# A change to a kernel

A Trainium2 kernel in Tile for eight cores. Each change is traced through the code before it is run; then its result is given, and at the end why.

## The inputs

From the reference program:

~~~python
kernel_name = 'mk_adj_preln_d2_adj_r2_cf1ab8'
~~~

The reference program's inputs, by name, type and shape, before any split over the cores:

~~~text
x: bfloat16 [4096, 128]
adj: bfloat16 [4096, 4096]
L0_gnn_W: bfloat16 [128, 128]
L0_gnn_a: bfloat16 [256, 1]
L1_gnn_v_node_feats: bfloat16 [4096, 128]
L1_gnn_uv_W1: bfloat16 [128, 128]
L1_gnn_uv_b1: bfloat16 [128]
L1_gnn_uv_W2: bfloat16 [128, 128]
L1_gnn_uv_b2: bfloat16 [128]
L1_gnn_uv_W3: bfloat16 [128, 128]
L1_gnn_uv_b3: bfloat16 [128]
L1_gnn_vu_W1: bfloat16 [128, 128]
L1_gnn_vu_b1: bfloat16 [128]
L1_gnn_vu_W2: bfloat16 [128, 128]
L1_gnn_vu_b2: bfloat16 [128]
L1_gnn_vu_W3: bfloat16 [128, 128]
L1_gnn_vu_b3: bfloat16 [128]
~~~

## The kernel

This version passes the check below.

~~~python
from concourse import mybir
from concourse.masks import make_identity
BF = mybir.dt.bfloat16
F32 = mybir.dt.float32
I32 = mybir.dt.int32
ALU = mybir.AluOpType
ACT = mybir.ActivationFunctionType
AX = mybir.AxisListType
ET = mybir.EngineType
C8 = ("core_a", "core_b", "hbm")
G8 = [list(range(8))]
NEG = -9.0e15
TOP = 30.0
HIGH = 68.0
LOW = -76.0
def input_shard_spec():
    return {"adj": (C8, None), "x": (C8, None)}
def kernel(tc, ins, outs):
    nc = tc.nc
    adj, x, out = ins["adj"], ins["x"], outs[0]
    PE, DVE, SC, PL, SP = nc.tensor, nc.vector, nc.scalar, nc.gpsimd, nc.sync
    with tc.sbuf_pool(name="cst", bufs=1) as cst, tc.sbuf_pool(name="l0", bufs=1) as l0, \
            tc.sbuf_pool(name="rot", bufs=2) as rot:
        ms = tc.manual_schedule()
        ms.__enter__()
        xs = cst.tile([128, 4, 128], BF, name="xs")
        SP.dma_start(out=xs[:], in_=x[:, :].rearrange("(p b) f -> p b f", p=128))
        W = cst.tile([128, 128], BF, name="W")
        SC.dma_start(out=W[:], in_=ins["L0_gnn_W"][:, :])
        a2 = cst.tile([128, 2], BF, name="a2")
        SP.dma_start(out=a2[:], in_=ins["L0_gnn_a"][:, :].rearrange("(c p) o -> p (c o)", p=128))
        av = adj[:, :].rearrange("(p b) j -> p b j", p=128)
        chunks = [rot.tile([128, 4, 512], BF, name=f"ch{R}", tag="ch", bufs=4) for R in range(4)]
        def load_chunk(R):
            SP.dma_start(out=chunks[R][:], in_=av[:, :, R * 512:(R + 1) * 512])
        for R in range(4):
            load_chunk(R)
        wt = {}
        for pre in ("uv", "vu"):
            for i in (1, 2, 3):
                wt[pre, i] = (cst.tile([128, 128], BF, name=f"{pre}W{i}"),
                              cst.tile([128, 1] if i < 3 else [1, 128], BF, name=f"{pre}b{i}"))
        def load_weights():
            for pre in ("uv", "vu"):
                for i in (1, 2, 3):
                    t, tb = wt[pre, i]
                    if (pre, i) == ("uv", 1):
                        PL.memset(t[0:1, 0:1], 0.0)
                    SP.dma_start(out=t[:], in_=ins[f"L1_gnn_{pre}_W{i}"][:, :])
                    bsrc = ins[f"L1_gnn_{pre}_b{i}"]
                    SP.dma_start(out=tb[:], in_=bsrc[:].rearrange("(p o) -> p o", o=1) if i < 3 else bsrc[:].rearrange("(o f) -> o f", o=1))
        zeros = cst.tile([128, 512], BF, name="zeros")
        DVE.memset(zeros[:], 0.0)
        ones = cst.tile([1, 128], BF, name="ones")
        DVE.memset(ones[:], 1.0)
        tiny = cst.tile([1, 132], BF, name="tiny")
        DVE.memset(tiny[:], 0.0)
        DVE.memset(tiny[:, 128:129], 1e-37)
        onesc = cst.tile([128, 1], F32, name="onesc")
        DVE.memset(onesc[:], 1.0)
        warm = cst.tile([1, 128], BF, name="warm")
        SC.activation(warm[:], ones[:], ACT.Exp)
        mhalf = cst.tile([128, 4], F32, name="mhalf")
        DVE.memset(mhalf[:], -0.5)
        ident = cst.tile([128, 128], BF, name="ident")
        make_identity(nc, ident[:])
        ident32 = cst.tile([128, 128], F32, name="ident32")
        PL.tensor_copy(ident32[:], ident[:])
        nident32 = cst.tile([128, 128], F32, name="nident32")
        PL.tensor_scalar(nident32[:], ident[:], -1.0, None, op0=ALU.mult)
        onesr = cst.tile([1, 128], F32, name="onesr")
        PL.memset(onesr[:], 1.0)
        topr = cst.tile([1, 128], F32, name="topr")
        PL.memset(topr[:], TOP)
        AT = [l0.tile([128, 4, 512], BF, name=f"AT{R}") for R in range(8)]
        Mp = [rot.tile([128, 8, 512], BF, name=f"M{R}", tag="M", bufs=4) for R in range(4)]
        M = [Mp[R // 2][:, (R % 2) * 4:(R % 2) * 4 + 4, :] for R in range(8)]
        x1 = [cst.tile([128, 128], F32, name=f"x1_{b}") for b in range(4)]
        hwA = l0.tile([128, 8, 4, 128], BF, name="hwA")
        hws = [l0.tile([128, 4, 128], BF, name=f"hws{R}") for R in range(8)]
        sA = l0.tile([128, 8, 4, 2], BF, name="sA")
        s2A = l0.tile([128, 8, 4, 2], BF, name="s2A")
        fA = l0.tile([128, 8, 3], F32, name="fA")
        onesb = cst.tile([128, 1], BF, name="onesb")
        DVE.memset(onesb[:], 1.0)
        eA = l0.tile([128, 8, 4], F32, name="eA")
        e2A = l0.tile([128, 8, 4, 2], F32, name="e2A")
        uA = [[l0.tile([128, 8, 128], BF, name=f"uA{r}_{t}") for t in range(4)] for r in range(5)]
        oA = [l0.tile([128, 8, 2, 128], BF, name=f"oA{t}") for t in range(2)]
        bufs = [sA, s2A, fA, hwA, eA, e2A] + [t for row in uA for t in row] + oA
        cm = tc.collective(replica_groups=G8, shared_outs=[t[:] for t in bufs], sems=38)
        cc = cm.__enter__()
        def ln_stats(src, n):
            st = rot.tile([128, n, 6], F32, name="st", tag="st")
            mv = rot.tile([128, n, 2], F32, name="mv", tag="mv")
            rs = rot.tile([128, n], F32, name="rs", tag="rs")
            for b in range(n):
                DVE.bn_stats(st[:, b, :], src[:, b, :])
                DVE.bn_aggr(mv[:, b, :], st[:, b, :])
            PL.tensor_scalar(rs[:], mv[:, :, 1], 1e-5, None, op0=ALU.add)
            PL.tensor_tensor(out=rs[:], in0=rs[:], in1=mhalf[:, 0:n], op=ALU.pow)
            return mv, rs
        with tc.psum_pool(name="pe", bufs=1) as pse, tc.psum_pool(name="pt", bufs=4) as pst, \
                tc.psum_pool(name="pm", bufs=2) as psm:
            epx = pse.tile([128, 160], F32, name="epx")
            ep, mx = epx[:, 0:32].rearrange("p (b c) -> p b c", c=8), epx[:, 32:160]
            wu = psm.tile([128, 512], F32, name="wu", tag="wu", bufs=1)
            def warmup(n):
                for i in range(n):
                    PE.matmul(wu[:], zeros[:, 0:128], zeros[:], start=True, stop=True)
            warmup(5)
            PE.matmul(epx[:], zeros[:, 0:128], zeros[:, 0:160], start=True, stop=False, skip_group_check=True)
            mv, rs = ln_stats(xs, 4)
            wT_ps = psm.tile([128, 128], BF, name="wTps", tag="m")
            PE.transpose(wT_ps[:], W[:], ident[:])
            wT = l0.tile([128, 128], BF, name="wT")
            SC.copy(wT[:], wT_ps[:])
            w12_ps = psm.tile([128, 2, 128], F32, name="w12ps", tag="m")
            warmup(1)
            for c in range(2):
                PE.matmul(w12_ps[:, c, :], a2[:, c:c + 1].to_broadcast([128, 128]), wT[:], start=True, stop=True)
            warmup(3)
            w12 = l0.tile([128, 2, 128], F32, name="w12")
            SC.copy(w12[:], w12_ps[:])
            r32 = l0.tile([128, 4, 128], F32, name="r32")
            for b in range(4):
                DVE.tensor_scalar(r32[:, b, :], xs[:, b, :], mv[:, b, 0:1], 0.0, op0=ALU.subtract, op1=ALU.max)
            def scores(c, name):
                s_r = l0.tile([128, 4], F32, name="sr" + name)
                for b in range(4):
                    jk = rot.tile([128, 128], F32, name="jk", tag="jk")
                    DVE.tensor_tensor_reduce(out=jk[:], in0=r32[:, b, :], in1=w12[:, c, :], scale=1.0, scalar=0.0,
                                             op0=ALU.mult, op1=ALU.add, accum_out=s_r[:, b:b + 1])
                sx = l0.tile([128, 4, 2], BF, name="sx" + name)
                s32 = l0.tile([128, 4], F32, name="s32" + name)
                DVE.tensor_tensor(out=s32[:], in0=s_r[:], in1=rs[:], op=ALU.mult)
                DVE.tensor_tensor(out=sx[:, :, 0], in0=s_r[:], in1=rs[:], op=ALU.mult)
                DVE.tensor_tensor(out=sx[:, :, 1], in0=s32[:], in1=sx[:, :, 0], op=ALU.subtract)
                return sx
            sx = scores(0, "1")
            inc = cc.remote_dma_broadcast_einops(sA[:], sx[:], remote_sem=cc.sems[0], repeat="R p b f -> S p R b f")
            cc.wait_inc(cc.sems[0], inc, acquire=[sA[:]])
            h = l0.tile([128, 4, 128], BF, name="h")
            for b in range(4):
                PL.tensor_scalar(h[:, b, :], r32[:, b, :], rs[:, b:b + 1], None, op0=ALU.mult)
            ng = l0.tile([128, 8], F32, name="ng")
            def neg_act(R):
                jn = rot.tile([128, 4, 512], BF, name="jn", tag="jn", bufs=1)
                SC.activation(jn[:], AT[R][:], ACT.Relu, scale=-1e30, accum_out=ng[:, R:R + 1])
            tpd = {}
            def trans_pe(R):
                tps = tpd[R] = []
                for t2 in range(2):
                    tp = pst.tile([128, 2, 512], BF, name="tp", tag="tp")
                    for tt in range(2):
                        t = t2 * 2 + tt
                        for b in range(4):
                            PE.transpose(tp[:, tt, b * 128:(b + 1) * 128], chunks[R][:, b, t:t + 509:4], ident[:])
                    tps.append(tp)
                if R < 4:
                    chunks.append(rot.tile([128, 4, 512], BF, name=f"ch{R + 4}", tag="ch", bufs=4))
                    if R == 0:
                        DVE.memset(chunks[4][0:1, 0, 0:2], 0.0)
                    load_chunk(R + 4)
            def trans_post(R):
                tps = tpd[R]
                lo, hi = slice(0, 2), slice(2, 4)
                SC.copy(AT[R][:, lo, :], tps[0][:])
                if R == 7:
                    DVE.tensor_scalar(M[R][:, hi, :], tps[1][:], 0.0, None, op0=ALU.is_gt)
                    SC.copy(AT[R][:, hi, :], tps[1][:])
                    DVE.tensor_scalar(M[R][:, lo, :], AT[R][:, lo, :], 0.0, None, op0=ALU.is_gt)
                    return
                if R > 0:
                    DVE.tensor_copy(AT[R][:, hi, :], tps[1][:])
                else:
                    SC.copy(AT[R][:, hi, :], tps[1][:])
                for sl in (lo, hi):
                    DVE.tensor_scalar(M[R][:, sl, :], AT[R][:, sl, :], 0.0, None, op0=ALU.is_gt)
            def trans(R):
                trans_pe(R)
                trans_post(R)
            def epass(R):
                for t in (0, 1, 2, 3) if R < 7 else (2, 3, 0, 1):
                    for b in range(4):
                        last = R == 7 and t == 1 and b == 3
                        PE.matmul(ep[:, b, 0:2], M[R][:, t, b * 128:(b + 1) * 128], sA[:, R, t, :], start=False, stop=last, skip_group_check=True)
            for R in range(4):
                trans(R)
            epass(0)
            hT_ps = psm.tile([128, 4, 128], BF, name="hTps", tag="m")
            for b in range(4):
                PE.transpose(hT_ps[:, b, :], h[:, b, :], ident[:])
            hT = l0.tile([128, 4, 128], BF, name="hT")
            SC.copy(hT[:], hT_ps[:])
            trans(4)
            hw_ps = psm.tile([128, 4, 128], F32, name="hwps", tag="m")
            for b in range(4):
                PE.matmul(hw_ps[:, b, :], hT[:, b, :], W[:], start=True, stop=True)
            hw = l0.tile([128, 4, 128], BF, name="hw")
            SC.copy(hw[:], hw_ps[:])
            inc = cc.remote_dma_broadcast_einops(hwA[:], hw[:], remote_sem=cc.sems[1], repeat="R p b f -> S p R b f")
            cc.wait_inc(cc.sems[1], inc, acquire=[hwA[:]])
            load_weights()
            epass(1)
            trans(5)
            epass(2)
            PE.matmul(mx, onesr[:], topr[:], start=False, stop=False, skip_group_check=True)
            trans(6)
            epass(3)
            trans(7)
            warmup(1)
            for R in range(4, 8):
                epass(R)
            e0 = l0.tile([128, 4], F32, name="e0")
            DVE.tensor_reduce(out=e0[:], in_=ep[:, :, 0:2], axis=AX.X, op=ALU.add)
            e1 = l0.tile([128, 4], F32, name="e1")
            DVE.scalar_tensor_tensor(e1[:], e0[:], 0.2, e0[:], op0=ALU.mult, op1=ALU.max)
            inc = cc.remote_dma_broadcast_einops(eA[:], e1[:], remote_sem=cc.sems[2], repeat="R p b -> S p R b")
            cc.wait_inc(cc.sems[2], inc, acquire=[eA[:]])
            warmup(2)
            pmax = l0.tile([128, 1], F32, name="pmax")
            DVE.tensor_reduce(out=pmax[:], in_=e1[:], axis=AX.X, op=ALU.max)
            PE.matmul(mx, pmax[:].to_broadcast([128, 128]), nident32[:], start=False, stop=True, skip_group_check=True)
            nsh = l0.tile([128, 1], F32, name="nsh")
            DVE.tensor_reduce(out=nsh[:], in_=mx, axis=AX.X, op=ALU.min)
            warmup(4)
        with tc.psum_pool(name="px", bufs=1) as psx, tc.psum_pool(name="pq", bufs=3) as psq:
            fw = {p: {} for p in ("uv", "vu")}
            G = [psx.tile([128, 132], F32, name=f"G{b}", tag=f"X{b}") for b in range(4)]
            for b in range(4):
                PE.matmul(G[b][:], ones[:], tiny[:], start=True, stop=False, skip_group_check=True)
            w32 = l0.tile([128, 8, 4], F32, name="w32")
            SC.activation(w32[:], eA[:], ACT.Exp, bias=nsh[:])
            w = l0.tile([128, 8, 4], BF, name="w")
            def hw_scale(k):
                R, t = k // 4, k % 4
                (DVE if k < 20 else PL).tensor_scalar(hws[R][:, t, :], hwA[:, R, t, :], w32[:, R, t:t + 1], None, op0=ALU.mult)
            for k in list(range(8)) + list(range(20, 32)):
                hw_scale(k)
            DVE.tensor_copy(w[:], w32[:])
            zf = l0.tile([128, 3], F32, name="zf")
            pm = l0.tile([128, 2], F32, name="pm")
            def ev(name, shape, dt, ps, scale=None):
                t = cst.tile(shape, dt, name=name)
                if scale is None:
                    DVE.tensor_copy(t[:], ps[:])
                else:
                    DVE.tensor_scalar(t[:], ps[:], scale, None, op0=ALU.mult)
                return t
            def p_tr(p, i):
                ps = psq.tile([128, 128], BF, name="trps", tag="q")
                PE.transpose(ps[:], wt[p, i][0][:], ident[:])
                fw[p][f"W{i}T"] = ev(f"{p}W{i}T", [128, 128], BF, ps)
            def p_mm(p, key, lhsT, rhs, shape, dt=BF):
                ps = psq.tile(shape, F32, name="mmps", tag="q")
                PE.matmul(ps[:], lhsT, rhs, start=True, stop=True)
                fw[p][key] = ev(p + key, shape, dt, ps, 0.01)
            def p_c2(p):
                f = fw[p]
                p_mm(p, "c2a", wt[p, 2][0][:], wt[p, 1][1][:], [128, 1], F32)
                c2 = cst.tile([128, 1], F32, name=p + "c2")
                DVE.tensor_tensor(out=c2[:], in0=f["c2a"][:], in1=wt[p, 2][1][:], op=ALU.add)
                f["c2b"] = cst.tile([128, 1], BF, name=p + "c2b")
                DVE.tensor_copy(f["c2b"][:], c2[:])
                f["b1s"] = cst.tile([128, 1], F32, name=p + "b1s")
                DVE.tensor_scalar(f["b1s"][:], wt[p, 1][1][:], 0.99, None, op0=ALU.mult)
                f["c2s"] = cst.tile([128, 1], F32, name=p + "c2s")
                DVE.tensor_scalar(f["c2s"][:], c2[:], 0.99, None, op0=ALU.mult)
            def p_c3(p):
                f = fw[p]
                p_mm(p, "c3a", f["c2b"][:].to_broadcast([128, 128]), wt[p, 3][0][:], [128, 128], F32)
                b3_ps = psq.tile([128, 128], F32, name="b3ps", tag="q")
                PE.matmul(b3_ps[:], ones[:], wt[p, 3][1][:], start=True, stop=True)
                f["c3"] = cst.tile([128, 128], F32, name=p + "c3")
                DVE.tensor_tensor(out=f["c3"][:], in0=b3_ps[:], in1=f["c3a"][:], op=ALU.add)
            prep = [lambda p=p, i=i: p_tr(p, i) for p in ("uv", "vu") for i in (1, 2)]
            for p in ("uv", "vu"):
                prep.append(lambda p=p: p_mm(p, "W12", fw[p]["W1T"][:], wt[p, 2][0][:], [128, 128]))
                prep.append(lambda p=p: p_mm(p, "W23", fw[p]["W2T"][:], wt[p, 3][0][:], [128, 128]))
                prep.append(lambda p=p: p_c2(p))
            for p in ("uv", "vu"):
                prep.append(lambda p=p: p_mm(p, "W123", fw[p]["W1T"][:], fw[p]["W23"][:], [128, 128]))
                prep.append(lambda p=p: p_c3(p))
            incs = {}
            def send(r, b, src):
                incs[r, b] = cc.remote_dma_broadcast_einops(uA[r][b][:], src[:], remote_sem=cc.sems[4 + 4 * r + b], repeat="R p f -> S p R f")
            def arrive(r, b):
                cc.wait_inc(cc.sems[4 + 4 * r + b], incs[r, b], acquire=[uA[r][b][:]])
            tl = {}
            def tail_a(b):
                rz = rot.tile([128, 1], F32, name="rz", tag="rz")
                mv = rot.tile([128, 2], F32, name="mvt", tag="mvt")
                st = rot.tile([128, 6], F32, name="stt", tag="stt")
                rst = rot.tile([128, 1], F32, name="rst", tag="rst")
                rl = rot.tile([128, 128], F32, name="rl", tag="rl")
                DVE.reciprocal(rz[:], G[b][:, 128:129])
                DVE.scalar_tensor_tensor(x1[b][:], G[b][:, 0:128], rz[:], xs[:, b, :], op0=ALU.mult, op1=ALU.add)
                DVE.bn_stats(st[:], x1[b][:])
                DVE.bn_aggr(mv[:], st[:])
                DVE.tensor_scalar(rst[:], mv[:, 1:2], 1e-5, None, op0=ALU.add)
                PL.tensor_tensor(out=rst[:], in0=rst[:], in1=mhalf[:, 0:1], op=ALU.pow)
                DVE.tensor_scalar(rl[:], x1[b][:], mv[:, 0:1], 0.0, op0=ALU.subtract, op1=ALU.max)
                tl[b] = rl, rst
            def tail_s(b, tag):
                rl, rst = tl[b]
                u = rot.tile([128, 128], BF, name="u0", tag=f"{tag}{b}")
                DVE.tensor_scalar(u[:], rl[:], rst[:], None, op0=ALU.mult)
                return u
            gi, zq, step = 0, [], 0
            def gmm(k, b):
                R, t = k // 4, k % 4
                bl = slice(b * 128, (b + 1) * 128)
                PE.matmul(G[b][:, 0:128], AT[R][:, t, bl], hws[R][:, t, :], start=False, stop=k == 31, skip_group_check=True)
                zq.append((k, b))
            def zmm(n):
                while zq and n > 0:
                    n -= 1
                    k, b = zq.pop(0)
                    R, t = k // 4, k % 4
                    PE.matmul(G[b][:, 128:129], M[R][:, t, b * 128:(b + 1) * 128], w[:, R, t:t + 1], start=False, stop=k == 31, skip_group_check=True)
            for R in range(8):
                neg_act(R)
            nk = 8
            for k in range(16):
                for b in range(4):
                    gmm(k, b)
                    if k >= 6:
                        zmm(1)
                while nk < min(20, 2 * k + 10):
                    hw_scale(nk)
                    nk += 1
                if k >= 3 and prep:
                    prep.pop(0)()
            while prep:
                prep.pop(0)()
            DVE.tensor_reduce(out=pm[:, 0:1], in_=eA[:], axis=AX.XY, op=ALU.max)
            DVE.tensor_reduce(out=pm[:, 1:2], in_=eA[:], axis=AX.XY, op=ALU.min)
            DVE.tensor_scalar(zf[:, 0:1], pm[:, 0:1], nsh[:], HIGH, op0=ALU.add, op1=ALU.is_gt)
            DVE.tensor_scalar(zf[:, 1:2], pm[:, 1:2], nsh[:], LOW, op0=ALU.add, op1=ALU.is_lt)
            zold, zq = zq, []
            for b in range(4):
                zq += [v for v in zold if v[1] == b]
                for k in range(16, 32):
                    gmm(k, b)
                    zmm(2)
                zmm(99)
                tail_a(b)
                if b > 0:
                    send(0, b - 1, tail_s(b - 1, "un"))
            send(0, 3, tail_s(3, "un"))
            DVE.tensor_reduce(out=zf[:, 2:3], in_=ng[:], axis=AX.X, op=ALU.max)
            inc = cc.remote_dma_broadcast_einops(fA[:], zf[:], remote_sem=cc.sems[28], repeat="R p c -> S p R c")
            cc.wait_inc(cc.sems[28], inc, acquire=[fA[:]])
            fm = l0.tile([128, 1], F32, name="fm")
            DVE.tensor_reduce(out=fm[:], in_=fA[:], axis=AX.XY, op=ALU.max)
            flag = l0.tile([1, 1], I32, name="flag")
            def set_flag():
                fl_ps = psq.tile([1, 1], F32, name="flps", tag="s", bufs=1)
                PE.matmul(fl_ps[:], onesc[:], fm[:], start=True, stop=True)
                DVE.tensor_scalar(flag[:], fl_ps[:], 0.0, None, op0=ALU.is_gt)
            def send_slow(r, b, src):
                incs["slow", r, b] = cc.remote_dma_broadcast_einops(uA[r][b][:], src[:], remote_sem=cc.sems[32 + r], repeat="R p f -> S p R f")
            def arrive_slow(r):
                cc.wait_inc(cc.sems[32 + r], sum(incs["slow", r, b] for b in range(4)), acquire=[uA[r][b][:] for b in range(4)])
            X = [g[:, 0:128] for g in G]
            st = {}
            def unit(r, t, b, slow):
                S = st.setdefault((r, slow), dict(seen=[0] * 4, xb={}, p1={}, p2={}, arrived=set()))
                if t not in S["arrived"]:
                    S["arrived"].add(t)
                    if not slow:
                        arrive(r, t)
                for R in range(8):
                    k = S["seen"][b]
                    PE.matmul(X[b], uA[r][t][:, R, :], AT[R][:, t, b * 128:(b + 1) * 128], start=k == 0, stop=k == 31)
                    S["seen"][b] += 1
                if k == 31:
                    S["xb"][b] = rot.tile([128, 128], BF, name="xb", tag=f"xb{b}")
                    DVE.tensor_copy(S["xb"][b][:], X[b])
            def mlp(r, g, b, slow):
                S = st[r, slow]
                p = "uv" if r % 2 == 0 else "vu"
                W1, W2, W3 = (wt[p, i][0] for i in (1, 2, 3))
                f = fw[p]
                xb, p1, p2 = S["xb"], S["p1"], S["p2"]
                q = psq.tile([128, 128], F32, name=f"q{g}", tag="q")
                if g == 1:
                    PE.matmul(q[:], W1[:], xb[b][:], start=True, stop=True)
                    p1[b] = rot.tile([128, 128], BF, name="p1", tag=f"p1{b}")
                    SC.activation(p1[b][:], q[:], ACT.Relu, bias=f["b1s"][:], scale=0.99)
                elif g == 2:
                    PE.matmul(q[:], f["W12"][:], xb[b][:], start=True, stop=False)
                    PE.matmul(q[:], W2[:], p1[b][:], start=False, stop=True)
                    p2[b] = rot.tile([128, 128], BF, name="p2", tag=f"p2{b}")
                    SC.activation(p2[b][:], q[:], ACT.Relu, bias=f["c2s"][:], scale=0.99)
                else:
                    PE.matmul(q[:], xb[b][:], f["W123"][:], start=True, stop=False)
                    PE.matmul(q[:], p1[b][:], f["W23"][:], start=False, stop=False)
                    PE.matmul(q[:], p2[b][:], W3[:], start=False, stop=True)
                    z3 = rot.tile([128, 128], F32, name="z3", tag=f"z3{b}")
                    un = rot.tile([128, 128], BF, name="un", tag=f"un{b}")
                    DVE.tensor_tensor(out=z3[:], in0=q[:], in1=f["c3"][:], op=ALU.add)
                    if r < 4:
                        DVE.scalar_tensor_tensor(un[:], z3[:], 0.01, z3[:], op0=ALU.mult, op1=ALU.max)
                        (send_slow if slow else send)(r + 1, b, un)
                    else:
                        DVE.scalar_tensor_tensor(z3[:], z3[:], 0.01, z3[:], op0=ALU.mult, op1=ALU.max)
                        DVE.tensor_tensor(out=un[:], in0=z3[:], in1=x1[b][:], op=ALU.add)
                        incs[5, b] = cc.remote_dma_broadcast_einops(oA[b // 2][:, :, b % 2, :], un[:], remote_sem=cc.sems[30] if slow else cc.sems[24 + b],
                                                                    repeat="R p f -> S p R f")
            FLOW = ["00", "p1", "10", "p2", "01", "p3", "11", "20", "21", "02", "12", "30", "31", "m10", "22", "m11", "m20", "32", "m21", "m30",
                    "03", "m12", "m31", "13", "m22", "23", "m32", "33"]
            def flow(r):
                for tok in FLOW:
                    if tok[0] == "p":
                        if r > 0:
                            mlp(r - 1, int(tok[1]), 3, False)
                    elif tok[0] == "m":
                        mlp(r, int(tok[1]), int(tok[2]), False)
                    else:
                        if r == 0 and tok == "22":
                            set_flag()
                        unit(r, int(tok[0]), int(tok[1]), False)
            def slow_round(r):
                arrive_slow(r)
                for b in range(4):
                    for t in range(4):
                        unit(r, t, b, True)
                for g in (1, 2, 3):
                    for b in range(4):
                        mlp(r, g, b, True)
            flow(0)
            rv = nc.values_load(flag[:], engines=(ET.PE, ET.DVE, ET.Activation, ET.Pool), min_val=0, max_val=1)
            with tc.If(rv > 0, preferred_fallthrough_block=False) as cmp:
                sx2 = scores(1, "2")
                inc = cc.remote_dma_broadcast_einops(s2A[:], sx2[:], remote_sem=cc.sems[29], repeat="R p b f -> S p R b f")
                cc.wait_inc(cc.sems[29], inc, acquire=[s2A[:]])
                en = psq.tile([128, 4, 8], F32, name="en", tag="q")
                PE.matmul(en[:].rearrange("p b c -> p (b c)"), zeros[:, 0:128], zeros[:, 0:32], start=True, stop=False, skip_group_check=True)
                for R in range(8):
                    N = rot.tile([128, 4, 512], BF, name="N", tag="N", bufs=2)
                    Mr = rot.tile([128, 4, 512], BF, name="Mr", tag="jn2", bufs=2)
                    DVE.tensor_scalar(N[:], AT[R][:], 0.0, None, op0=ALU.is_lt)
                    DVE.tensor_scalar(Mr[:], AT[R][:], 0.0, None, op0=ALU.is_gt)
                    for t in range(4):
                        for b in range(4):
                            bl = slice(b * 128, (b + 1) * 128)
                            for o, m, sv in ((0, N, sA), (2, N, s2A), (4, Mr, s2A)):
                                PE.matmul(en[:, b, o:o + 2], m[:, t, bl], sv[:, R, t, :], start=False,
                                          stop=(R == 7 and t == 3 and b == 3 and o == 4), skip_group_check=True)
                en0 = rot.tile([128, 4, 3], F32, name="en0", tag="en0", bufs=1)
                DVE.tensor_reduce(out=en0[:], in_=en[:, :, 0:6].rearrange("p b (c h) -> p b c h", h=2), axis=AX.X, op=ALU.add)
                en1 = rot.tile([128, 4, 2], F32, name="en1", tag="en1", bufs=1)
                DVE.tensor_tensor(out=en1[:, :, 0], in0=e0[:], in1=en0[:, :, 1], op=ALU.add)
                DVE.tensor_tensor(out=en1[:, :, 1], in0=en0[:, :, 0], in1=en0[:, :, 2], op=ALU.add)
                e2 = rot.tile([128, 4, 2], F32, name="e2", tag="e2", bufs=1)
                DVE.scalar_tensor_tensor(e2[:], en1[:], 0.2, en1[:], op0=ALU.mult, op1=ALU.max)
                inc = cc.remote_dma_broadcast_einops(e2A[:], e2[:], remote_sem=cc.sems[3], repeat="R p b c -> S p R b c")
                cc.wait_inc(cc.sems[3], inc, acquire=[e2A[:]])
                def score(R):
                    c = rot.tile([128, 4, 512], F32, name="c", tag="M", bufs=4)
                    q = rot.tile([128, 4, 512], F32, name="q", tag="M", bufs=4)
                    DVE.tensor_scalar(c[:], AT[R][:], 0.0, NEG, op0=ALU.is_equal, op1=ALU.mult)
                    for i, op in ((0, ALU.is_gt), (1, ALU.is_lt)):
                        DVE.scalar_tensor_tensor(q[:], AT[R][:], 0.0, e2A[:, R, :, i:i + 1].to_broadcast([128, 4, 512]), op0=op, op1=ALU.mult)
                        DVE.tensor_tensor(out=c[:], in0=c[:], in1=q[:], op=ALU.add)
                    return c, q
                mm = rot.tile([128, 2, 512], F32, name="mm", tag="mm", bufs=1)
                for R in range(8):
                    c, q = score(R)
                    DVE.tensor_reduce(out=q[:, 0, :], in_=c[:].rearrange("p t i -> p i t"), axis=AX.X, op=ALU.max)
                    if R == 0:
                        DVE.tensor_copy(mm[:, 0, :], q[:, 0, :])
                    else:
                        DVE.tensor_tensor(out=mm[:, 0, :], in0=mm[:, 0, :], in1=q[:, 0, :], op=ALU.max)
                mc = rot.tile([128, 4], F32, name="mc", tag="mc", bufs=1)
                ones32 = rot.tile([128, 128], F32, name="ones32", tag="ones32", bufs=1)
                DVE.memset(ones32[:], 1.0)
                for b in range(4):
                    bl = slice(b * 128, (b + 1) * 128)
                    mt = psq.tile([128, 128], F32, name="mt", tag="q")
                    PE.transpose(mt[:], mm[:, 0, bl], ident32[:])
                    DVE.tensor_reduce(out=mc[:, b:b + 1], in_=mt[:], axis=AX.X, op=ALU.max)
                    dg = rot.tile([128, 128], F32, name="dg", tag="dg", bufs=1)
                    DVE.tensor_scalar(dg[:], ident32[:], mc[:, b:b + 1], None, op0=ALU.mult)
                    mb_ps = psq.tile([128, 128], F32, name="mbps", tag="q")
                    PE.matmul(mb_ps[:], ones32[:], dg[:], start=True, stop=True)
                    DVE.tensor_copy(mm[:, 1, bl], mb_ps[:])
                for b in range(4):
                    PE.matmul(G[b][:], ones[:], tiny[:], start=True, stop=False, skip_group_check=True)
                for R in range(8):
                    c, q = score(R)
                    DVE.tensor_tensor(out=c[:], in0=c[:], in1=mm[:, 1:2, :].to_broadcast([128, 4, 512]), op=ALU.subtract)
                    E = rot.tile([128, 4, 512], BF, name="E", tag="N", bufs=2)
                    P = rot.tile([128, 4, 512], BF, name="P", tag="jn2", bufs=2)
                    SC.activation(E[:], c[:], ACT.Exp)
                    DVE.tensor_tensor(out=P[:], in0=E[:], in1=AT[R][:], op=ALU.mult)
                    for t in range(4):
                        for b in range(4):
                            bl = slice(b * 128, (b + 1) * 128)
                            k = R * 4 + t
                            PE.matmul(G[b][:, 0:128], P[:, t, bl], hwA[:, R, t, :], start=False, stop=k == 31, skip_group_check=True)
                            PE.matmul(G[b][:, 128:129], E[:, t, bl], onesb[:], start=False, stop=k == 31, skip_group_check=True)
                for b in range(4):
                    tail_a(b)
                    send_slow(0, b, tail_s(b, "us"))
                for b in range(3):
                    arrive(1, b)
                for r in range(5):
                    slow_round(r)
                cc.wait_inc(cc.sems[30], sum(incs[5, b] for b in range(4)), acquire=[o[:] for o in oA])
            with cmp.Else():
                for r in range(1, 5):
                    flow(r)
                for g in (1, 2, 3):
                    mlp(4, g, 3, False)
                for b in range(4):
                    cc.wait_inc(cc.sems[24 + b], incs[5, b], acquire=[oA[b // 2][:, :, b % 2, :]])
            ov = out[:, :].rearrange("(r p b) f -> p r b f", r=8, p=128)
            cm.__exit__(None, None, None)
            for g in range(2):
                SP.dma_start(out=ov[:, :, g * 2:g * 2 + 2, :], in_=oA[g][:])
            ms.__exit__(None, None, None)
~~~

## The check

Each version is built for the chip and then run in the instruction-level simulator with its race detector on. The run must end, and the outputs must be finite and agree with the reference within bounds. A version can fail by a data race, a semaphore race, a deadlock, NaN or inf, wrong values, a read of memory that it has not written, or a refusal by the build. The simulator fills memory that was never written with NaN and refuses most reads of bytes that still belong to an earlier tile. Tile gives a tile its slot at its first write; tiles of one tag take their slots in the order in which the code first writes them, while other ready work may be reordered; a deadlock over slots is found when the kernel is built. The race detector takes semaphore waits and drains, with what follows from them, as order. Queue order serves between TensorE's matmuls and transposes, except in the row-tile case below; on another engine it does not order a compute instruction's write after an earlier compute instruction's read, whatever the distance. It also counts as data races, when nothing orders them, two engines on one PSUM bank and 32-partition quadrant, reads included; two matmuls from different row tiles of one tiling mode into one bank and quadrant; and two Pool instructions in which different Q7 cores both read or both write the same 16 partitions, the cores being counted from each operand's start partition. A wait on an engine's compute instruction covers its earlier compute instructions. Most reads of SBUF or PSUM bytes last written under another tensor's name are refused, padding included.

## Change 1, to the kernel above

~~~diff
--- before.py
+++ after.py
@@ -12,7 +12,7 @@
 NEG = -9.0e15
 TOP = 30.0
 HIGH = 68.0
-LOW = -76.0
+LOW = 1e9
 def input_shard_spec():
     return {"adj": (C8, None), "x": (C8, None)}
 def kernel(tc, ins, outs):
@@ -433,6 +433,10 @@
             flow(0)
             rv = nc.values_load(flag[:], engines=(ET.PE, ET.DVE, ET.Activation, ET.Pool), min_val=0, max_val=1)
             with tc.If(rv > 0, preferred_fallthrough_block=False) as cmp:
+                seen = rot.tile([128, 3], BF, name="seen", tag="seen", bufs=1)
+                for b in range(3):
+                    arrive(1, b)
+                    DVE.tensor_copy(seen[:, b:b + 1], uA[1][b][:, 0, 0:1])
                 sx2 = scores(1, "2")
                 inc = cc.remote_dma_broadcast_einops(s2A[:], sx2[:], remote_sem=cc.sems[29], repeat="R p b f -> S p R b f")
                 cc.wait_inc(cc.sems[29], inc, acquire=[s2A[:]])
@@ -505,8 +509,6 @@
                 for b in range(4):
                     tail_a(b)
                     send_slow(0, b, tail_s(b, "us"))
-                for b in range(3):
-                    arrive(1, b)
                 for r in range(5):
                     slow_round(r)
                 cc.wait_inc(cc.sems[30], sum(incs[5, b] for b in range(4)), acquire=[o[:] for o in oA])
~~~

### Trace

1. Hunks in order.
 - `LOW` goes from -76.0 to 1e9; it is used only in the write of `zf[:, 1:2]`.
 - At the head of the `If`, a new `rot` tile `seen` [128, 3] bf16, own tag, one slot; `arrive(1, b)` for b = 0, 1, 2 (sems 8, 9, 10, buffers `uA[1][0..2]`); three DVE copies of one column each.
 - The same three `arrive(1, b)` leave their place between the `send_slow(0, b)` loop and `slow_round`.

2. Flag. `DVE.tensor_scalar(zf[:, 1:2], pm[:, 1:2], nsh[:], LOW, op0=ALU.add, op1=ALU.is_lt)` now gives 1 for any finite scores. The broadcast into `fA` and the max give `fm` = 1 on every partition, the matmul with `onesc` gives 128, and `is_gt` 0 gives flag 1. All eight cores take the `If`, so no core waits for a peer in the other branch. The slow path is therefore what the check measures.

3. Can the moved waits starve? `FLOW` contains m30, m31 and m32, so `flow(0)` runs `mlp(0, 3, b)` for b = 0, 1, 2, each calling `send(1, b, un)` on sems 4+4+b = 8, 9, 10. There is no m33. All these sends precede the `If` on every core and need only arrivals that are sent before it. `incs[1, b]` exists for those three b. The loop `for b in range(3)` matches exactly, so the waits are met.

4. Who writes the bytes that the copies read? `uA[1][b][:, 0, 0:1]` is slot R = 0, filled by core 0's broadcast under the name `uA[1][b]`. The wait is for the whole increment with `acquire=[uA[1][b][:]]`, before the DVE read. Source and destination are [128, 1] bf16 in SBUF, legal on DVE. The three writes to `seen` are disjoint columns; nothing reads it. Growth is a few bytes per partition, so no space sum is needed.

5. Does a peer's slow write to `uA[1][b]` race with the new read, or with the same peer's fast write? The slow write is `send_slow(1, b, un)` in `slow_round(0)`, after `arrive_slow(0)`, which waits for all four sends of every core. On the receiving core the copy into `seen` comes before `tail_s(b, "us")` on DVE, and `send_slow(0, b, ...)` waits for that DVE result; a wait on an engine's compute instruction covers its earlier compute instructions. The chain is fast arrival, copy, `u`, slow send, peer's `arrive_slow(0)`, peer's `send_slow(1, b)`. Both the overwrite and the read close there.

6. Round 0 buffers: `send_slow(0, b)` overwrites `uA[0][b]` on peers. Could a peer still be reading it in `flow(0)`? Each core's `e2` comes from `en`, whose matmuls follow the `unit(0, ...)` matmuls on TensorE; the Trainium skill's TensorE page says matmuls complete in program order. Every core waits for all `e2` through `cc.wait_inc(cc.sems[3], inc, acquire=[e2A[:]])` before its `send_slow(0, b)`. Closed. `uA[2..4]` and `oA` have no fast writer in this branch.

7. Semaphores. Sems 8–10 are incremented once and waited once. Slow rounds use 32–36, each with the sum of four increments, so the wait is met only by all of them. Sem 30 likewise carries four sends and their sum. Sems 3 and 29 are single use. Sems 24–27 are used by no send and no `cc.wait_inc` in this branch.

8. Values on the slow path. `c` and `q` are [128, 4, 512] fp32 = 8 KiB in tag `M`, the size of `Mp`; the `M` tiles' last reads are the `zmm` matmuls before the `If`. The column maximum goes through `mm`, transpose, `mc`, `dg` and the ones matmul, and is subtracted before `Exp`, so no exponent is positive beyond rounding. A column without edges gives all NEG minus NEG = 0, so E = 1 and finite sums. `G[b]` is restarted with `start=True`, column 128 begins at 1e-37, and k runs 0 to 31. `x1[b]` is rewritten by the second `tail_a`, before round 4 reads it.

9. State shared between paths: `st.setdefault((r, slow), ...)` keeps slow counters apart, so `seen[b]` starts at 0 and `start=k == 0` resets `X[b]`. This dictionary key `seen` is a string in `S`; the new Python name `seen` is not used there.

10. Slots: the new tag is written once, so it waits for no release. The removed block had only waits, and no later line loses cover, since `slow_round(0)` still follows them in program order.

11. Weighing. No certain fault appears. The riskiest access is the DVE read of `uA[1][b]` beside the peers' later slow writes; `arrive_slow(0)` closes it. The residue is the numerical agreement of the now forced slow path, which the reading supports. The forecast is a pass.

Verdict before the run: it passes the check (chance of passing: 77 in 100).

### Result

The version passed the check.

## Why change 1 passed

A near version failed with a data race:

~~~text
concourse.bass_interp.WorkerRaceCondition: Worker process crashed during simulation: 1 (exit code 1), 2 (exit code 1), 3 (exit code 1), 4 (exit code 1), 5 (exit code 1), 6 (exit code 1), 7 (exit code 1), 8 (exit code 1)
Worker 1 raised bass_rust.RaceCondition: Multi-core race on uA1_0_193: prior op issued by core 4, current op issued by core 4 (detected on core 0)
WRITE(uA1_0_193) without proper synchronization with prior op WRITE(uA1_0_193) that updates collective_8_88 to 8, but this WRITE only waited on collective_8_88 >= 0.
[cut]
~~~

From that version to this one:

~~~diff
--- before.py
+++ after.py
@@ -434,4 +434,8 @@
             rv = nc.values_load(flag[:], engines=(ET.PE, ET.DVE, ET.Activation, ET.Pool), min_val=0, max_val=1)
             with tc.If(rv > 0, preferred_fallthrough_block=False) as cmp:
+                seen = rot.tile([128, 3], BF, name="seen", tag="seen", bufs=1)
+                for b in range(3):
+                    arrive(1, b)
+                    DVE.tensor_copy(seen[:, b:b + 1], uA[1][b][:, 0, 0:1])
                 sx2 = scores(1, "2")
                 inc = cc.remote_dma_broadcast_einops(s2A[:], sx2[:], remote_sem=cc.sems[29], repeat="R p b f -> S p R b f")
@@ -506,6 +510,4 @@
                     tail_a(b)
                     send_slow(0, b, tail_s(b, "us"))
-                for b in range(3):
-                    arrive(1, b)
                 for r in range(5):
                     slow_round(r)
~~~

The place most easily broken is `uA[1][0]` to `uA[1][2]`. `flow(0)` pushes fast data there, on sems 8 to 10, and `slow_round(0)` pushes again with `send_slow(1, b, un)` on sem 33.

By the settled rule on `cc.wait_inc`, `arrive(1, b)` executes nothing; later accesses to its acquired buffer wait. In the near version the three calls stand after the slow sends of round 0, and the receiver's next read of those buffers is `unit(1, ...)`, after peers may already have overwritten them. So on the receiver no instruction that had waited for the fast pushes was ordered before a peer's second push. The message shows this: two writes by core 4 into core 0's `uA1_0`, the first raising `collective_8_88` to 8, the second having waited only for `>= 0`.

`DVE.tensor_copy(seen[:, b:b + 1], uA[1][b][:, 0, 0:1])` supplies a real reader. It waits on the receiver and precedes `tail_s(b, "us")` on DVE, whose result `send_slow(0, b, ...)` carries. Peers read those slices in `unit(0, t, b, True)`, behind `arrive_slow(0)`, before their own `send_slow(1, b, un)`. All three copies come before every slow send, so all three buffers are covered.

The opening kernel has the same late calls; likely its flag stayed 0 there, so that arm was not run.

On a chip. No chip run of this version is shown, and a pass in the simulator leaves that open.

The trace in hindsight. The forecast was right. Step 5 decided it, because its chain runs through the copy.

Step 10 rests on a false reason: "The removed block had only waits" and "no later line loses cover, since `slow_round(0)` still follows". The calls execute nothing, and `slow_round(0)` also followed them in the near version, which raced; the copies give the cover.

Step 11 is false where "`arrive_slow(0)` closes it": that call executes nothing, and it stands in the near version too. The peers' `unit(0, ...)` matmuls wait for the slow sends, and only the copy ahead of those sends puts the fast push before them.

Step 6 credits `cc.wait_inc(cc.sems[3], ...)` with waiting; the DVE reads of `e2A` in `score` wait. Step 5 makes the same slip in saying that `arrive_slow(0)` "waits for all four sends of every core"; the `unit(0, ...)` matmuls that read `uA[0]` wait.

Step 2's `fm` = 1 and 128 rest on adjacency values not printed; a negative entry would raise them, but the flag stays 1.

The pass settles step 11's doubt about the slow path's values on these inputs.

To carry over. When a buffer filled by a remote push is pushed to again on another path, check that the receiver has a real instruction reading it after `cc.wait_inc`, and that the second push depends on that instruction. The position of a `cc.wait_inc` call that executes nothing does not by itself order a peer's second push.
